# A change to a kernel

A Trainium2 kernel in raw Bass. Each change is traced through the code before it is run; then its result is given, and at the end why.

## The inputs

From the reference program:

~~~python
kernel_name = 'mk_flamingo_gated_d1_seqx_r4_4389c5'
~~~

The reference program's inputs, by name, type and shape:

~~~text
x: float32 [8, 256, 256]
ctx_1024: float32 [8, 256, 256]
mask_BxS2_bf1: bool [8, 256]
mask_BxSxS2_bf1: bool [8, 256, 256]
g_xattn: float32 [1]
g_ffn: float32 [1]
L0_xattn_Wq: float32 [256, 256]
L0_xattn_Wk: float32 [256, 256]
L0_xattn_Wv: float32 [256, 256]
L0_xattn_Wo: float32 [256, 256]
L0_xattn_bo: float32 [256]
L0_ffn_clip_x: float32 [1]
L0_ffn_clip_down: float32 [1]
L0_ffn_w_gate: float32 [704, 256]
L0_ffn_w_up: float32 [704, 256]
L0_ffn_w_down: float32 [256, 704]
~~~

## The kernel

This version passes the check below. Parts that the changes do not touch are left out, as marked.

~~~python
from contextlib import ExitStack
import concourse.bass as bass
from concourse import mybir
P = 128
ALU = mybir.AluOpType
ACT = mybir.ActivationFunctionType
AX = mybir.AxisListType
F32 = mybir.dt.float32
BF16 = mybir.dt.bfloat16
U8 = mybir.dt.uint8
MAGIC = 12582912.0
QMAX = 127.0
MASKED = 1e30
EPS = 1e-5
class Chain:
    def __init__(self, engine, sem):
        self.engine, self.sem, self.base, self.n = engine, sem, 0, 0
    def then(self, instruction):
        instruction.then_inc(self.sem, 1)
        self.n += 1
        return self.base + self.n
    def wait(self):
        self.engine.wait_ge(self.sem, self.base + self.n)
    def step(self, instruction):
        self.then(instruction)
        self.wait()
    def loop(self, i, per_iteration):
        self.before = self.base + self.n
        self.per = per_iteration
        self.base, self.n = self.before + i * per_iteration, 0
    def end(self, iterations):
        assert self.n == self.per, (self.n, self.per)
        self.base, self.n = self.before + iterations * self.per, 0
def flamingo_block(nc, x, ctx_in, mask_rows, mask_full, g_xattn, g_ffn, Wq, Wk, Wv, Wo, bo,
                   clip_x, clip_down, w_gate, w_up, w_down, out):
    B, S, E = x.shape
    I = w_gate.shape[0]
    H = 16
    D = E // H
    EC = E // P
    QC = S // P
    NT = B * QC
    T = B * S
    IC = -(-I // P)
    ILAST = I - (IC - 1) * P
    GROUPS = H // 4
    TERM_GROUPS = ((0, 3, 0), (3, 2, 1), (5, 1, 2))
    HI, MID, LO = (0, 2), (1, 1), (2, 0)
    KR = 6 * D
    KM = KR + 2
    HH = H // 2
    NCH = 4
    CW = T // NCH
    CT = CW // P
    PE_AT = {("pv", 3): H + 1, "max_tr": 1, ("back", 3): H + 3, ("pv", 0): 5, "att_tr": H + 5, "out": H + 7,
             ("pv", 1): 9, "next_max_tr": 9, ("back", 0): 11, ("pv", 2): 13, ("back", 1): 13, ("back", 2): H}
    DVE_AT = {("rec", 0): 12, ("div", 0): 13, ("rec", 1): 14, ("div", 1): 14, ("rec", 2): H, ("div", 2): H + 1,
              ("div", 3): H + 5, ("rec", 3): H + 4, "residual": H + 8, ("stats", 0): H + 10, ("stats", 1): H + 11,
              "means": H + 12, "row_max": H + 15}
    ACT_AT = {("ot", 3): H + 1, "max": 1, ("ot", 0): 7, "att": H + 5, ("ot", 1): 11, "next_max": 9, ("ot", 2): 13}
    POOL_CHUNKS, DVE_CHUNKS = (1, 4), (0, 2, 3, 5)
    SCALE = float(D) ** -0.5
    assert E == 2 * P and S == 2 * P and D == 16 and CW == 512
    scratch = nc.dram_tensor("qk_parts", (B, 2, 3, E, S), BF16).ap()
    x_dram = x.rearrange("b (c p) e -> p (b c) e", p=P)
    ctx_dram = ctx_in.rearrange("b (c p) e -> p (b c) e", p=P)
    out_dram = out.rearrange("b (c p) e -> p (b c) e", p=P)
    with ExitStack() as stack:
        def sb(name, shape, dt=F32):
            return stack.enter_context(nc.sbuf_tensor(name, shape, dt))
        def pb(name, shape, dt=F32):
            return stack.enter_context(nc.psum_tensor(name, shape, dt))
        def sem(name):
            return stack.enter_context(nc.semaphore(name))
        x_rows = sb("x_rows", [P, NT, E])
        w_t = sb("w_t", [P, 4, EC, E])
        v_all = sb("v_all", [P, NT, E])
        v_cur = sb("v_cur", [P, 2, QC, H, 2 * D])
        mask_u8 = sb("mask_u8", [P, NT, S], U8)
# ... lines 80 to 90 left out
        wd_scale = sb("wd_scale", [P, E])
        wd_diag = sb("wd_diag", [P, EC, P])
        neg_max = sb("neg_max", [P, 2, QC, H])
        max_f = sb("max_f", [HH, 2, S])
        max_parts = sb("max_parts", [HH, 2, 2, S], BF16)
        rec = sb("rec", [P, 2, QC, 4])
        stats1 = sb("stats1", [P, 2, QC, 6])
        mv1 = sb("mv1", [P, 2, QC, 2])
        rs1 = sb("rs1", [P, 2, QC])
        newton = sb("newton", [P, 3, QC])
        minus_half = sb("minus_half", [P, QC])
        stats2 = sb("stats2", [P, QC, 6])
        mv2_now = sb("mv2_now", [P, QC, 2])
        mv2 = sb("mv2", [P, NT, 2])
        rs2 = sb("rs2", [P, NT])
        row_max = sb("row_max", [P, NT])
        scal = sb("scal", [P, 24])
        mask_sum = sb("mask_sum", [P, NT])
        mask_all = sb("mask_all", [P, 1])
        full_rows = sb("full_rows", [P, 1], mybir.dt.int32)
        pad_u8 = sb("pad_u8", [NT, P], U8)
        pad_f = sb("pad_f", [NT, P])
        magic = sb("magic", [P, 1])
        minus_masked = sb("minus_masked", [P, 1])
        poison = sb("poison", [P, NT])
        gate_x = sb("gate_x", [P, NT])
        w_amax = sb("w_amax", [P, 2 * IC + EC])
        w_scale = sb("w_scale", [P, 2 * IC + EC])
        w_inv = sb("w_inv", [P, 2 * IC + EC])
        w_scale_x = sb("w_scale_x", [P, 2 * IC])
        h_max = sb("h_max", [P, NCH * IC])
        x_shift = sb("x_shift", [P, NT])
        big = sb("big", [P, IC * T])
        words = 2 * H * S // 2
        q_st = big[:, 0:words].bitcast(BF16).rearrange("p (a h s) -> p a h s", a=2, h=H)
        k_st = big[:, words:2 * words].bitcast(BF16).rearrange("p (a h s) -> p a h s", a=2, h=H)
        ctx_rows = big[:, 2 * words:2 * words + 2 * QC * E].rearrange("p (a c e) -> p a c e", a=2, c=QC)
        p_buf = big[:, 2 * words:2 * words + HH * QC * S].rearrange("p (h c s) -> p h c s", h=HH, c=QC)
        h_all = big[:, :].rearrange("p (c t) -> p c t", c=IC)
        arena = sb("arena", [P, 8192])
        used = [0]
        def part(size, first=False):
            used[0] = size if first else used[0] + size
            assert used[0] <= 8192
            return arena[:, used[0] - size:used[0]]
        w_rows = part(4 * EC * E, True).rearrange("p (w c e) -> p w c e", w=4, c=EC)
        xn = part(2 * QC * E).rearrange("p (a c e) -> p a c e", a=2, c=QC)
        xn_t = part(2 * EC * S).rearrange("p (a n) -> p a n", a=2)
        ctx_t = part(2 * EC * S).rearrange("p (a n) -> p a n", a=2)
        parts = part(2 * 2 * 3 * EC * S // 2).bitcast(BF16).rearrange("p (a w k n) -> p a w k n", a=2, w=2, k=3)
        resid = sb("resid", [P, 2, 2, EC * S])
        o_t = part(2 * S, True).rearrange("p (a s) -> p a s", a=2)
        att = part(2 * QC * E).rearrange("p (a c e) -> p a c e", a=2, c=QC)
        att_t = part(EC * S).rearrange("p (c s) -> p c s", c=EC)
        centred = part(QC * E).rearrange("p (c e) -> p c e", c=QC)
        xq = part(2 * CT * E, True).rearrange("p (a t e) -> p a t e", a=2, t=CT)
        xq_b = part(CT * E // 2).bitcast(BF16).rearrange("p (t e) -> p t e", t=CT)
        xq_t = part(EC * T // 2).bitcast(BF16).rearrange("p (c t) -> p c t", c=EC)
        silu = part(3 * CW).rearrange("p (a t) -> p a t", a=3)
        up_scaled = part(CW)
        h_round = wgu_rows[:].rearrange("p g c e -> p (g c e)").rearrange(
            "p (a c t) -> p a c t", a=CT, c=IC)
        hq = part(IC * T // 2, True).bitcast(BF16).rearrange("p (c t) -> p c t", c=IC)
        bank_a = pb("bank_a", [P, 2, 512])
        bank_b = pb("bank_b", [P, 4, 512])
        bank_o = pb("bank_o", [P, 512])
        bank_m = pb("bank_m", [P, 512])
        spare = (bank_o, bank_m)
        x_in = [sem(f"x_in{p}") for p in range(2)]
        c_in = [sem(f"c_in{p}") for p in range(2)]
        w_in = [sem(f"w_in{w}") for w in range(4)]
        ffn_w_in, mask_in, pad_in, small_in = sem("ffn_w_in"), sem("mask_in"), sem("pad_in"), sem("small_in")
        parts_out = [sem(f"parts_out{p}") for p in range(2)]
        stack_in = [[sem(f"stack_in{p}{h}") for h in range(2)] for p in range(2)]
        max_in = [sem(f"max_in{h}") for h in range(2)]
        stored = sem("stored")
        idents, consts, ones_rows = sem("idents"), sem("consts"), sem("ones_rows")
        w_tr, w_ready = sem("w_tr"), sem("w_ready")
        tanhs, tg_ready = sem("tanhs"), sem("tg_ready")
        mask_ready, pad_ready = sem("mask_ready"), sem("pad_ready")
        gate_ready, carrier = sem("gate_ready"), sem("carrier")
        all_ready, full_counted, full_ready = sem("all_ready"), sem("full_counted"), sem("full_ready")
        stats_done, rstd_done, xn_ready = sem("stats_done"), sem("rstd_done"), sem("xn_ready")
        xt_done, ct_done = sem("xt_done"), sem("ct_done")
        xn_t_ready, ctx_t_ready = sem("xn_t_ready"), sem("ctx_t_ready")
        q_done, k_done, v_done = sem("q_done"), sem("k_done"), sem("v_done")
        hi_done, mid_done, lo_done = sem("hi_done"), sem("mid_done"), sem("lo_done")
        res_done = sem("res_done")
        v_stored = sem("v_stored")
        w_scaled, w_rounded, w_whole = sem("w_scaled"), sem("w_rounded"), sem("w_whole")
        wq_tr, wq_ready = sem("wq_tr"), sem("wq_ready")
        diag_ready, diag_done, wd_scale_ready = sem("diag_ready"), sem("diag_done"), sem("wd_scale_ready")
        a_done, max_done = sem("a_done"), sem("max_done")
        mt_done, mf_done, mp_done = sem("mt_done"), sem("mf_done"), sem("mp_done")
        s_done, exp_done = sem("s_done"), sem("exp_done")
        v_ready = sem("v_ready")
        pv_done, ot_done = sem("pv_done"), sem("ot_done")
        ot_tr, nrm_done = sem("ot_tr"), sem("nrm_done")
        at_tr, at_done = sem("at_tr"), sem("at_done")
        wo_done, x_res_ready, x2_done = sem("wo_done"), sem("x_res_ready"), sem("x2_done")
        means_done, centre_done = sem("means_done"), sem("centre_done")
        row_done = sem("row_done")
        rs2_ready, amax_part, amax_spread, scale_ready = (
            sem("rs2_ready"), sem("amax_part"), sem("amax_spread"), sem("scale_ready"))
        poison_sum, x_over_scale = sem("poison_sum"), sem("x_over_scale")
        xq_ready, xq_tr, xq_t_ready = sem("xq_ready"), sem("xq_tr"), sem("xq_t_ready")
        pool_h_done, up_copied, pool_x = sem("pool_h_done"), sem("up_copied"), sem("pool_x")
        gate_done, up_done, silu_done, h_done = sem("gate_done"), sem("up_done"), sem("silu_done"), sem("h_done")
        pad_zero, h_scale_ready = sem("pad_zero"), sem("h_scale_ready")
        y_rounded, y_free, hq_ready = sem("y_rounded"), sem("y_free"), sem("hq_ready")
        down_done, y_scaled, out_ready = sem("down_done"), sem("y_scaled"), sem("out_ready")
        out_last = sem("out_last")
        dve_chain, pool_chain = sem("dve_chain"), sem("pool_chain")
        G, CLIP, TG, EXPC, SIG = (scal[:, n:n + 2] for n in (0, 2, 4, 6, 8))
        AMAX, S_X, INV_X, HMAX, S_H, INV_H, OUT_S, PSUM_, PALL, TMP, TMP2 = (scal[:, n:n + 1] for n in range(10, 21))
        block = stack.enter_context(nc.Block())
        def tiles(b):
            return slice(QC * b, QC * b + QC) if isinstance(b, int) else bass.ds(b * QC, QC)
        def tile(t):
            return slice(t, t + 1) if isinstance(t, int) else bass.ds(t, 1)
        def at_head(places, h, b, p, first=False, ahead=True):
            return [(what, b - 1, 1 - p) if at >= H else (what, b, p) for what, at in places.items()
                    if at == h + H and not first or at == h and (ahead or "next" not in what)]
        def leftover(places):
            return [what for what, at in sorted(places.items(), key=lambda x: x[1]) if at >= H]
        def w_load(queue, n, w):
            queue.dma_start(w_rows[:, n], w.rearrange("(c p) e -> p c e", p=P)).then_inc(w_in[n], 16)
        def ctx_load(queue, b):
            if b >= 2:
                queue.wait_ge(ct_done, b - 1)
            queue.dma_start(ctx_rows[:, b % 2], ctx_dram[:, tiles(b)]).then_inc(c_in[b % 2], 16)
        def product_free(n, c):
            if c in POOL_CHUNKS:
                return pool_h_done, 2 * n + (c // 3 + 1)
            return h_done, 4 * n + (DVE_CHUNKS.index(c) + 1)
        def alone(engine):
            engine.sem_inc(carrier, 1)
        def pairs(engine, first, last, step):
            with engine.Fori(0, (last - first + 1) // 2) as i:
                step(i * 2 + first, first % 2, i)
                step(i * 2 + (first + 1), 1 - first % 2, i)
        @block.sync
        def _(sp):
            def x_load(b):
                if b >= 2:
                    sp.wait_ge(x_in[b % 2], 16 * (b // 2))
                sp.dma_start(x_rows[:, tiles(b)], x_dram[:, tiles(b)]).then_inc(x_in[b % 2], 16)
            for p in range(2):
                sp.sem_inc(parts_out[p], 16)
            x_load(0)
            w_load(sp, 0, Wq)
            x_load(1)
            ctx_load(sp, 1)
            x_load(2)
            x_load(3)
            ctx_load(sp, 2)
            x_load(4)
            ctx_load(sp, 3)
            for n, v in enumerate((g_xattn, g_ffn, clip_x, clip_down)):
                sp.dma_start(scal[:, n:n + 1], v.partition_broadcast(P)).then_inc(small_in, 16)
            sp.dma_start(tg_bo[:], bo.partition_broadcast(P)).then_inc(small_in, 16)
            sp.dma_start(pad_u8[:], mask_rows.rearrange("b (c p) -> (b c) p", p=P)).then_inc(pad_in, 16)
            for g, w in enumerate((w_gate, w_up)):
                sp.dma_start(wgu_rows[:, g, 0:IC - 1],
                              w[0:(IC - 1) * P].rearrange("(c p) e -> p c e", p=P)).then_inc(ffn_w_in, 16)
                sp.dma_start(wgu_rows[0:ILAST, g, IC - 1], w[(IC - 1) * P:I]).then_inc(ffn_w_in, 16)
            sp.dma_start(wd_rows[:], w_down.rearrange("(c p) i -> p c i", p=P)).then_inc(ffn_w_in, 16)
            for b in range(5, B):
                x_load(b)
            w_load(sp, 3, Wo)
            def stack_load(b, p, half):
                h = slice(HH * half, HH * half + HH)
                parts_of = [scratch[tile(b), w].rearrange("a k (d h) s -> (a k d) h s", h=H) for w in range(2)]
                done = stack_in[p][half]
                for at, n, k in TERM_GROUPS:
                    sp.dma_start(q_st[at * D:(at + n) * D, p, h], parts_of[0][0:n * D, h]).then_inc(done, 16)
                    sp.dma_start(k_st[at * D:(at + n) * D, p, h], parts_of[1][k * D:(k + n) * D, h]
                                 ).then_inc(done, 16)
            def max_rows(b, p, half):
                sp.wait_ge(mp_done, 2 * b + half + 1)
                for k in range(2):
                    sp.dma_start(q_st[KR + k:KR + k + 1, p, HH * half:HH * half + HH],
                                 max_parts[:, half, k]).then_inc(max_in[half], 16)
            for b in range(B):
                if b == 6:
                    max_rows(0, 0, 0)
                sp.wait_ge(mid_done, 2 * b + 2)
                sp.wait_ge(lo_done, 2 * b + 2)
                sp.dma_start(scratch[b].rearrange("w k (c p) s -> p (w k c) s", p=P),
                             parts[:, b % 2].rearrange("p w k (c s) -> p (w k c) s", c=EC)
                             ).then_inc(parts_out[b % 2], 16)
                if b + 4 < B:
                    ctx_load(sp, b + 4)
                if 1 <= b <= 4:
                    first, half = divmod(b - 1, 2)
                    sp.wait_ge(parts_out[first], 32)
                    stack_load(first, first, half)
            for p in range(2):
                sp.wait_ge(parts_out[p], 16 + 16 * B // 2)
            def step(b, p, i=None, ahead=True, after=True):
                max_rows(b, p, 1)
                if after:
                    sp.wait_ge(s_done, H * b + HH)
                    stack_load(b + 2, p, 0)
                if ahead:
                    max_rows(b + 1, 1 - p, 0)
                if after:
                    sp.wait_ge(s_done, H * b + H)
                    stack_load(b + 2, p, 1)
            step(0, 0)
            step(1, 1)
            pairs(sp, 2, 5, step)
            step(6, 0, after=False)
            step(7, 1, ahead=False, after=False)
            with sp.Fori(0, B - 1) as b:
                sp.wait_ge(out_ready, b + 1)
                sp.dma_start(out_dram[:, tiles(b)], x_rows[:, tiles(b)]).then_inc(stored, 16)
            sp.wait_ge(out_last, 1)
            sp.dma_start(out_dram[:, tiles(B - 1)], x_rows[:, tiles(B - 1)]).then_inc(stored, 16)
            sp.wait_ge(stored, 16 * B)
        @block.gpsimd
        def _(pool):
            chain = Chain(pool, pool_chain)
            pool.memset(ident_f[:], 0.0).then_inc(idents, 1)
            pool.memset(ident_b[:], 0.0).then_inc(idents, 1)
            pool.wait_ge(idents, 2)
            for m in (ident_f, ident_b):
                pool.affine_select(out=m[:], in_=m[:], compare_op=ALU.not_equal, fill=1.0, base=0,
                                   pattern=[[-1, P]], channel_multiplier=1).then_inc(idents, 1)
            chain.step(pool.memset(minus_half[:], -0.5))
            pool.sem_inc(rs2_ready, 1)
            pool.memset(wd_t[ILAST:P, IC - 1], 0.0).then_inc(pad_zero, 1)
            pool.wait_ge(pad_zero, 1)
            def rstd(y, var, v, t, out):
                alone(pool)
                chain.step(pool.tensor_scalar(v, var, EPS, None, ALU.add))
                chain.step(pool.tensor_tensor(y, v, minus_half[:], ALU.pow))
                chain.step(pool.tensor_tensor(t, v, y, ALU.mult))
                chain.step(pool.tensor_tensor(v, t, y, ALU.mult))
                alone(pool)
                chain.step(pool.tensor_scalar(t, v, -0.5, 1.5, ALU.mult, ALU.add))
                alone(pool)
                return pool.tensor_tensor(out, y, t, ALU.mult)
            def project_rstd(b, p, i=None):
                pool.wait_ge(stats_done, b + 1)
                rstd(rs1[:, p], mv1[:, p, :, 1], newton[:, 0], newton[:, 1], rs1[:, p]).then_inc(rstd_done, 1)
            def lo_parts(b, p):
                for w in range(2):
                    pool.wait_ge(mid_done, 2 * b + w + 1)
                    pool.tensor_tensor(parts[:, p, w, LO[w]], resid[:, p, w], parts[:, p, w, MID[w]],
                                       ALU.subtract).then_inc(lo_done, 1)
            def project(b, p, i=None):
                project_rstd(b + 3, 1 - p)
                lo_parts(b, p)
            for b in range(3):
                project_rstd(b, b % 2)
            pool.wait_ge(rstd_done, 3)
            pool.memset(k_st[KR:KM].rearrange("r a h s -> r (a h s)").bitcast(mybir.dt.uint32), 0x3F803F80
                        ).then_inc(ones_rows, 1)
            pool.wait_ge(ones_rows, 1)
            with pool.Fori(0, 2) as i:
                chain.loop(i, 10)
                project(i * 2, 0)
                project(i * 2 + 1, 1)
            chain.end(2)
            def v_copy(b, p):
                alone(pool)
                pool.tensor_copy(v_cur[:, p, :, :, 0:D],
                                 v_all[:, tiles(b)].rearrange("p c (h d) -> p c h d", h=H)).then_inc(v_ready, 1)
            def max_split(b, half):
                pool.wait_ge(mf_done, 2 * b + half + 1)
                alone(pool)
                chain.step(pool.tensor_copy(max_parts[:, half, 0], max_f[:, half]))
                pool.tensor_tensor(max_parts[:, half, 1], max_f[:, half], max_parts[:, half, 0],
                                   ALU.subtract).then_inc(mp_done, 1)
            def second_norm(b, centre=True):
                pool.wait_ge(means_done, b + 1)
                alone(pool)
                if centre:
                    pool.tensor_tensor(centred[:], x_rows[:, tiles(b)],
                                       mv2_now[:, :, 0:1].to_broadcast([P, QC, E]), ALU.subtract
                                       ).then_inc(centre_done, 1)
                alone(pool)
                chain.step(pool.tensor_copy(mv2[:, tiles(b)], mv2_now[:]))
                rstd(newton[:, 2], mv2_now[:, :, 1], newton[:, 0], newton[:, 1], rs2[:, tiles(b)]).then_inc(rs2_ready, 1)
            def step(b, p, i=None, first=False, ahead=True):
                if not first:
                    pool.wait_ge(max_in[1], 32 * b)
                max_split(b, 1)
                pool.tensor_tensor(x_rows[:, tiles(b)], x_rows[:, tiles(b)],
                                   tg_bo[:].unsqueeze(1).to_broadcast([P, QC, E]), ALU.add
                                   ).then_inc(x_res_ready, 1)
                if ahead:
                    if not first:
                        pool.wait_ge(pv_done, GROUPS * b)
                    v_copy(b + 1, 1 - p)
                    pool.wait_ge(max_in[0], 32 * (b + 1))
                    max_split(b + 1, 0)
                if not first:
                    second_norm(b - 1)
            project(4, 0)
            lo_parts(5, 1)
            max_split(0, 0)
            lo_parts(6, 0)
            lo_parts(7, 1)
            pool.wait_ge(v_stored, B + 1)
            pool.wait_ge(consts, 1)
            v_copy(0, 0)
            pool.wait_ge(tg_ready, 1)
            step(0, 0, first=True)
            with pool.Fori(0, 3) as i:
                chain.loop(i, 16)
                step(i * 2 + 1, 1)
                step(i * 2 + 2, 0)
            chain.end(3)
            step(7, 1, ahead=False)
            second_norm(B - 1, centre=False)
            pool.wait_ge(rs2_ready, B + 1)
            pool.wait_ge(pv_done, GROUPS * B)
            pool.memset(h_all[ILAST:P, IC - 1], 0.0).then_inc(pad_zero, 1)
            pool.wait_ge(pad_zero, 2)
            def over_scale(n, tiles_of):
                for t in tiles_of:
                    i = n * CT + t
                    done = pool.tensor_scalar(xq[:, n % 2, t], x_rows[:, i], mv2[:, i, 0:1], rs2[:, i:i + 1],
                                              ALU.subtract, ALU.mult)
                done.then_inc(pool_x, 1)
            pool.wait_ge(scale_ready, 1)
            pool.wait_ge(xq_ready, 1)
            over_scale(2, (0, 1))
            over_scale(2, (2, 3))
            for n in range(NCH):
                for m, c in enumerate(POOL_CHUNKS):
                    pool.wait_ge(silu_done, n * IC + c + 4)
                    pool.wait_ge(up_copied, 2 * n + m + 1)
                    pool.tensor_tensor(h_all[:, c, n * CW:(n + 1) * CW], up_scaled[:], silu[:, 1], ALU.mult
                                       ).then_inc(pool_h_done, 1)
                    if n == 0:
                        pool.wait_ge(xq_ready, 2)
                        over_scale(3, (2 * m, 2 * m + 1))
            with pool.Fori(0, B - 1) as b:
                pool.wait_ge(y_scaled, b + 5)
                pool.tensor_tensor(x_rows[:, tiles(b)], x_rows[:, tiles(b)], v_all[:, tiles(b)], ALU.add
                                   ).then_inc(out_ready, 1)
        @block.scalar
        def _(act):
            ctx_load(act, 0)
            w_load(act, 1, Wk)
            w_load(act, 2, Wv)
            act.dma_start(mask_u8[:], mask_full.rearrange("b (c p) s -> p (b c) s", p=P)).then_inc(mask_in, 16)
            act.sem_inc(silu_done, 3)
            def weight_copy(n):
                act.wait_ge(w_tr, n + 1)
                src = spare[n % 2][:].rearrange("p (c f) -> p c f", c=EC)
                if n < 2:
                    for c in range(EC):
                        done = act.activation(w_t[:, n, c].rearrange("p (d h) -> p d h", d=D),
                                              src[:, c].rearrange("p (h d) -> p d h", d=D), ACT.Copy)
                else:
                    done = act.activation(w_t[:, n], src, ACT.Copy)
                done.then_inc(w_ready, 1)
            def xt_copy(b, p):
                act.wait_ge(xt_done, b + 1)
                act.activation(xn_t[:, p], bank_b[:, p], ACT.Copy).then_inc(xn_t_ready, 1)
            def project(b, p, j, ahead=True, pieces=(0, 0, 0)):
                for w, done in enumerate((q_done, k_done)):
                    act.wait_ge(done, b + 1)
                    if w == 0:
                        act.wait_ge(parts_out[p], 16 * j + 16)
                    act.activation(parts[:, p, w, HI[w]], bank_a[:, w], ACT.Copy).then_inc(hi_done, 1)
                    if w == 0:
                        round_weights(pieces[0], pieces[1])
                for w in range(2):
                    act.wait_ge(res_done, 2 * b + w + 3)
                    act.activation(parts[:, p, w, MID[w]], resid[:, p, w], ACT.Copy).then_inc(mid_done, 1)
                    if w == 0:
                        act.wait_ge(v_done, b + 1)
                        act.activation(v_all[:, tiles(b)], bank_o[:].rearrange("p (c e) -> p c e", c=QC), ACT.Copy
                                       ).then_inc(v_stored, 1)
                if ahead:
                    xt_copy(b + 2, p)
                round_weights(pieces[1], pieces[2])
            for n in range(2):
                weight_copy(n)
            xt_copy(0, 0)
            weight_copy(2)
            xt_copy(1, 1)
            act.wait_ge(consts, 3)
            def max_copy(b, half, start=False):
                act.wait_ge(mt_done, 2 * b + half + 1)
                if not start:
                    act.wait_ge(mp_done, 2 * b + half - 1)
                act.activation(max_f[:, half], bank_m[0:HH, 0:S], ACT.Copy).then_inc(mf_done, 1)
            weight_pieces = [(wgu_rows[0:r, g, c], g * IC + c, r) for g in range(2) for c in range(IC)
                             for r in [P if c < IC - 1 else ILAST]]
            weight_pieces += [(wd_rows[:, c], 2 * IC + c, P) for c in range(EC)]
            def round_weights(first, last):
                if last > first:
                    act.wait_ge(w_scaled, 1)
                for rows, n, r in weight_pieces[first:last]:
                    act.activation(rows, rows, ACT.Identity, scale=w_inv[0:r, n:n + 1], bias=magic[0:r]
                                   ).then_inc(w_rounded, 1)
            def mask_biases(b):
                act.wait_ge(mask_in, 16)
                t = bass.ds(b * (2 * QC), 2 * QC)
                act.activation(mask_bias[:, t], mask_u8[:, t], ACT.Identity, scale=MASKED, bias=minus_masked[:]
                               ).then_inc(mask_ready, 1)
            def project_and_mask(b, p, j):
                project(b, p, j)
                mask_biases(b)
            pairs(act, 0, 3, project_and_mask)
            act.wait_ge(small_in, 80)
            act.activation(TG, G, ACT.Tanh).then_inc(tanhs, 1)
            act.activation(EXPC, CLIP, ACT.Exp, scale=-1.0).then_inc(tanhs, 1)
            weight_copy(3)
            project(4, 0, 2)
            act.wait_ge(ffn_w_in, 80)
            project(5, 1, 2, pieces=(0, 3, 5))
            max_copy(0, 0, True)
            project(6, 0, 3, ahead=False, pieces=(5, 8, 10))
            project(7, 1, 3, ahead=False, pieces=(10, 12, 14))
            def exp(b, h, start):
                act.wait_ge(s_done, H * b + h + 1)
                if not (start and h < HH):
                    act.wait_ge(pv_done, GROUPS * b + h // 4 - 1)
                act.activation(p_buf[:, h % HH], bank_a[:, h % 2].rearrange("p (c s) -> p c s", c=QC), ACT.Exp,
                               scale=SCALE).then_inc(exp_done, 1)
            def ot_copy(b, g, start=False):
                act.wait_ge(pv_done, GROUPS * b + g + 1)
                if not start:
                    act.wait_ge(ot_tr, GROUPS * b + g - 1)
                act.activation(o_t[:, g % 2], bank_o[:, 0:S], ACT.Copy).then_inc(ot_done, 1)
            def att_copy(b):
                act.wait_ge(at_tr, b + 1)
                act.activation(att_t[:], bank_m[:].rearrange("p (c s) -> p c s", c=EC), ACT.Copy
                               ).then_inc(at_done, 1)
            def ffn_weights(n):
                act.wait_ge(wq_tr, n + 1)
                bank = bank_b[:, n % 2].bitcast(BF16)
                if n < 6:
                    g, c = n // 3, 2 * (n % 3)
                    w = min(2 * P, I - c * P)
                    act.activation(wgu_t[:, g, :, c * P:c * P + w],
                                   bank[:, 0:2 * EC * P].rearrange("p (k f) -> p k f", k=EC)[:, :, 0:w],
                                   ACT.Copy).then_inc(wq_ready, 1)
                elif n < 9:
                    c = 2 * (n - 6)
                    w = 2 if n < 8 else 1
                    act.activation(wd_t[:, c:c + w], bank[:, 0:w * E].rearrange("p (c e) -> p c e", c=w),
                                   ACT.Copy).then_inc(wq_ready, 1)
                else:
                    act.activation(wd_t[0:ILAST, IC - 1], bank[0:ILAST, 0:E], ACT.Copy).then_inc(wq_ready, 1)
            def other(what, b, start=False):
                if what == "max":
                    max_copy(b, 1, start)
                elif what == "next_max":
                    max_copy(b + 1, 0)
                elif what == "att":
                    att_copy(b)
                else:
                    ot_copy(b, what[1], start and what[1] < 2)
            def step(b, p, i=None, first=False, ahead=True):
                for h in range(H):
                    exp(b, h, first)
                    for what, of, _ in at_head(ACT_AT, h, b, p, first, ahead):
                        other(what, of, first)
                    if not ahead and h >= HH:
                        ffn_weights(h - HH)
# ... lines 559 to 566 left out
            act.activation(scal[:, 21:22], magic[:], ACT.Silu)
            act.wait_ge(scale_ready, 1)
            def xq_copy(n):
                act.wait_ge(xq_tr, n + 1)
                act.activation(xq_t[:, :, bass.ds(n * CW, CW)],
                               bank_m[:].bitcast(BF16).rearrange("p (k t) -> p k t", k=EC), ACT.Copy
                               ).then_inc(xq_t_ready, 1)
# ... lines 574 to 587 left out
            for t in range(CT):
                done = act.activation(xq[:, 1, t], x_rows[:, CT + t], ACT.Identity, scale=rs2[:, CT + t:CT + t + 1],
                                      bias=x_shift[:, CT + t:CT + t + 1])
            done.then_inc(x_over_scale, 1)
            xq_copy(0)
            with act.Fori(0, NCH - 1) as n:
                silus(n)
            silus(3, copy=False)
            act.wait_ge(h_scale_ready, 1)
            with act.Fori(0, NCH) as n:
                for q in range(CT):
                    t = n * CT + q
# ... lines 600 to 603 left out
        def _(dve):
# ... lines 605 to 608 left out
            dve.memset(ones_f[:], 1.0).then_inc(consts, 1)
            for s, n in ((res_done, 2), (v_stored, 1), (h_done, 2), (pool_h_done, 1), (y_free, CT), (y_scaled, 4)):
                dve.sem_inc(s, n)
            def stats(b, p, j):
                dve.wait_ge(x_in[p], j * 16 + 16)
                alone(dve)
                for c in range(QC):
                    chain.then(dve.bn_stats(stats1[:, p, c], x_rows[:, tile(b * QC + c)]))
                chain.wait()
                alone(dve)
                for c in range(QC):
                    done = dve.bn_aggr(mv1[:, p, c], stats1[:, p, c])
                done.then_inc(stats_done, 1)
            def normalise(b, p):
                dve.wait_ge(rstd_done, b + 1)
                for c in range(QC):
                    done = dve.tensor_scalar(xn[:, p, c], x_rows[:, tile(b * QC + c)].squeeze(1),
                                             mv1[:, p, c, 0:1], rs1[:, p, c:c + 1], ALU.subtract, ALU.mult)
                done.then_inc(xn_ready, 1)
            def ctx_copy(b, p):
                dve.wait_ge(ct_done, b + 1)
                dve.tensor_copy(ctx_t[:, p], bank_b[:, 2 + p]).then_inc(ctx_t_ready, 1)
            def maxima(b, p, h, bank):
                dve.wait_ge(a_done, H * b + h + 1)
                dve.tensor_reduce(neg_max[:, p, :, h], bank.rearrange("p (c s) -> p c s", c=QC),
                                  axis=AX.X, op=ALU.max, negate=True).then_inc(max_done, 1)
# ... lines 635 to 651 left out
            def mask_sums(n):
                dve.wait_ge(mask_in, 16)
                t = bass.ds(n * (NT // 4), NT // 4)
                chain.then(dve.tensor_reduce(mask_sum[:, t], mask_u8[:, t], axis=AX.X, op=ALU.add))
            def weight_amax(g):
                dve.wait_ge(ffn_w_in, 80)
                chain.then(dve.tensor_reduce(w_amax[:, bass.ds(g * IC, IC - 1)], wgu_rows[:, tile(g), 0:IC - 1].squeeze(1),
                                             axis=AX.X, op=ALU.max, apply_absolute_value=True))
                chain.then(dve.tensor_reduce(w_amax[0:ILAST, bass.ds(g * IC + (IC - 1), 1)],
                                             wgu_rows[0:ILAST, tile(g), IC - 1].squeeze(1),
                                             axis=AX.X, op=ALU.max, apply_absolute_value=True))
# ... lines 663 to 670 left out
            ctx_copy(1, 1)
            with dve.Fori(0, 2) as i:
                chain.loop(i, 8)
                project(i * 2, 0, i)
# ... lines 675 to 689 left out
            dve.tensor_scalar(tg_bo[:], tg_bo[:], TG[:, 0:1], None, ALU.mult).then_inc(tg_ready, 1)
            chain.step(dve.tensor_scalar(EXPC, EXPC, 1.0, None, ALU.add))
            chain.then(dve.reciprocal(SIG, EXPC))
            dve.wait_ge(full_counted, 1)
            chain.step(dve.tensor_tensor(poison[:], mask_sum[:], bank_o[:, 0:NT], ALU.min))
            chain.step(dve.reciprocal(poison[:], poison[:]))
            chain.step(dve.tensor_scalar(poison[:], poison[:], 0.0, None, ALU.mult))
            dve.tensor_reduce(PSUM_, poison[:], axis=AX.X, op=ALU.add).then_inc(poison_sum, 1)
            dve.tensor_scalar(gate_x[:], poison[:], TG[:, 0:1], None, ALU.add).then_inc(gate_ready, 1)
            dve.tensor_copy(full_rows[:], bank_o[:, NT:NT + 1]).then_inc(full_ready, 1)
            project(6, 0, 3, xs=False, st=False, heads=range(8, 12))
            project(7, 1, 3, xs=False, st=False, heads=range(12, 16))
            rows = bank_m[:, 0:QC * P].rearrange("p (c h x) -> p c h x", c=QC, h=4)
            def reciprocals(b, g):
                dve.wait_ge(ot_tr, GROUPS * b + g + 1)
                chain.then(dve.reciprocal(rec[:, g % 2], rows[:, :, :, D]))
            def divide(b, p, g):
                chain.wait()
                dve.tensor_tensor(att[:, p, :, 4 * D * g:4 * D * (g + 1)].rearrange("p c (h d) -> p c h d", h=4),
                                  rows[:, :, :, 0:D],
                                  rec[:, g % 2].unsqueeze(3).to_broadcast([P, QC, 4, D]), ALU.mult
                                  ).then_inc(nrm_done, 1)
            def residual(b):
                dve.wait_ge(x_res_ready, b + 1)
                dve.wait_ge(wo_done, b + 1)
                for c in range(QC):
                    t = tile(b * QC + c)
                    done = dve.scalar_tensor_tensor(x_rows[:, t].squeeze(1), bank_m[:, c * E:(c + 1) * E],
                                                    gate_x[:, t], x_rows[:, t].squeeze(1), ALU.mult, ALU.add)
                done.then_inc(x2_done, 1)
            def row_stats(b, c):
                dve.wait_ge(x2_done, b + 1)
                alone(dve)
                chain.then(dve.bn_stats(stats2[:, c], x_rows[:, tile(b * QC + c)]))
            def row_means(b):
                chain.wait()
                dve.wait_ge(rs2_ready, b + 1)
                alone(dve)
                for c in range(QC):
                    done = dve.bn_aggr(mv2_now[:, c], stats2[:, c])
                done.then_inc(means_done, 1)
            def row_maxima(b):
                if isinstance(b, int) and b == B - 1:
                    dve.wait_ge(means_done, B)
                    for c in range(QC):
                        done = dve.tensor_scalar(centred[:, c], x_rows[:, b * QC + c], mv2_now[:, c, 0:1], None,
                                                 ALU.subtract)
                    done.then_inc(centre_done, 1)
                dve.wait_ge(centre_done, b + 1)
                dve.tensor_reduce(row_max[:, tiles(b)], centred[:], axis=AX.X, op=ALU.max, apply_absolute_value=True
                                  ).then_inc(row_done, 1)
            def whole_weights(u):
                ranges = ((wgu_b[:, :, 0:IC - 1], wgu_rows[:, :, 0:IC - 1]),
                          (wgu_b[0:ILAST, :, IC - 1], wgu_rows[0:ILAST, :, IC - 1]), (wd_b[:], wd_rows[:]))
                if u == 0:
                    dve.wait_ge(w_rounded, 2 * IC + EC)
                    for whole, rounded in ranges:
                        chain.then(dve.tensor_scalar(whole, rounded, -MAGIC, None, ALU.add))
                if u == 2:
                    chain.wait()
# ... lines 750 to 770 left out
            def step(b, p, first=False, ahead=True):
                for h in range(H):
                    for what, of, q in at_head(DVE_AT, h, b, p, first):
                        other(what, of, q)
                    if ahead:
                        maxima(b + 1, 1 - p, h, bank_b[:, h % 4])
                    elif h % 2:
                        whole_weights(h // 2)
            step(0, 0, first=True)
            with dve.Fori(0, 3) as i:
                chain.loop(i, 12)
                step(i * 2 + 1, 1)
# ... lines 783 to 787 left out
            dve.wait_ge(diag_done, 1)
            chain.step(dve.tensor_reduce(PALL, bank_o[:, E:E + P], axis=AX.X, op=ALU.add))
            chain.then(dve.tensor_tensor(SIG[:, 0:1], SIG[:, 0:1], PALL, ALU.add))
            dve.tensor_copy(wd_scale[:], bank_o[:, 0:E]).then_inc(wd_scale_ready, 1)
            dve.wait_ge(rs2_ready, B + 1)
# ... lines 793 to 795 left out
            def quant_scale(amax, sigmoid, scale, inverse):
                chain.step(dve.tensor_scalar(scale, amax, sigmoid, 1.0 / QMAX, ALU.mult, ALU.mult))
                chain.step(dve.reciprocal(inverse, scale))
# ... lines 799 to 801 left out
            chain.step(dve.tensor_scalar(rs2[:], rs2[:], INV_X, None, ALU.mult))
            dve.scalar_tensor_tensor(x_shift[:], mv2[:, :, 0], -1.0, rs2[:], ALU.mult, ALU.mult).then_inc(scale_ready, 1)
            def quantise(n, a):
                dve.wait_ge(xq_tr, n)
                if isinstance(n, int):
                    dve.wait_ge(x_over_scale, 1)
                else:
                    dve.wait_ge(pool_x, n * 2 - 2)
                chain.then(dve.tensor_scalar(xq_b[:], xq[:, tile(a)].squeeze(1), MAGIC, MAGIC, ALU.add, ALU.subtract))
            def clip():
                chain.wait()
                dve.tensor_scalar(xq_b[:], xq_b[:], QMAX, -QMAX - 1, ALU.min, ALU.max).then_inc(xq_ready, 1)
            for t in range(CT):
                chain.then(dve.tensor_scalar(xq[:, 0, t], x_rows[:, t], mv2[:, t, 0:1], rs2[:, t:t + 1],
                                             ALU.subtract, ALU.mult))
            chain.wait()
            chain.then(dve.tensor_scalar(xq_b[:], xq[:, 0], MAGIC, MAGIC, ALU.add, ALU.subtract))
            chain.then(dve.tensor_scalar(w_scale_x[:], w_scale[:, 0:2 * IC], S_X, None, ALU.mult))
            clip()
# ... lines 821 to 824 left out
            def h_maximum(n, c):
                r, u = (P if c < IC - 1 else ILAST), n * IC + c
                if c in POOL_CHUNKS:
                    dve.wait_ge(pool_h_done, 2 * n + c // 3 + 2)
                else:
                    dve.wait_ge(h_done, 4 * n + DVE_CHUNKS.index(c) + 3)
                chain.then(dve.tensor_reduce(h_max[0:r, tile(u)], h_all[0:r, c, bass.ds(n * CW, CW)], axis=AX.X, op=ALU.max,
                                             apply_absolute_value=True))
            def products(n, ahead=False):
# ... lines 834 to 847 left out
                h_maximum(n, 4)
            with dve.Fori(0, 2) as n:
                chain.loop(n, IC + 1)
                products(n, ahead=True)
# ... lines 852 to 862 left out
            def whole(b):
                def round_tile(i):
                    dve.wait_ge(y_rounded, i + 1)
                    dve.tensor_scalar(hq[:, :, i * P:(i + 1) * P], h_round[:, i % CT], -MAGIC, None, ALU.add
                                      ).then_inc(y_free, 1)
                def clip_tile(i):
                    t = slice(i * P, (i + 1) * P)
                    dve.wait_ge(y_free, i + CT + 1)
                    dve.tensor_scalar(hq[:, :, t], hq[:, :, t], QMAX, -QMAX - 1, ALU.min, ALU.max
                                      ).then_inc(hq_ready, 1)
# ... lines 873 to 880 left out
            def scale_down(b):
                if b == 0:
                    chain.wait()
                dve.wait_ge(down_done, b + 1)
                dve.tensor_tensor(v_all[:, tiles(b)], bank_b[:, b % 4].rearrange("p (c e) -> p c e", c=QC),
                                  wd_scale[:].unsqueeze(1).to_broadcast([P, QC, E]), ALU.mult
                                  ).then_inc(y_scaled, 1)
            for b in range(B):
                whole(b)
# ... lines 890 to 892 left out
            scale_down(B - 1)
            dve.wait_ge(y_scaled, B + 4)
            dve.tensor_tensor(x_rows[:, tiles(B - 1)], x_rows[:, tiles(B - 1)], v_all[:, tiles(B - 1)], ALU.add
                              ).then_inc(out_last, 1)
        @block.tensor
        def _(pe):
            mm, tr = nc.tensor.matmul, nc.tensor.transpose
            pe.wait_ge(idents, 4)
            def weight_tr(n):
                pe.wait_ge(w_in[n], 16)
                for k in range(EC):
                    for f in range(EC):
                        done = tr(spare[n % 2][:, k * E + f * P:k * E + (f + 1) * P],
                                  w_rows[:, n, f, k * P:(k + 1) * P], ident_f[:])
                done.then_inc(w_tr, 1)
# ... lines 908 to 920 left out
            def max_tr(b, p, half, used):
                pe.wait_ge(*used)
                pe.wait_ge(max_done, H * b + HH * (half + 1))
                for c in range(QC):
                    done = tr(bank_m[0:HH, c * P:(c + 1) * P], neg_max[:, p, c, HH * half:HH * (half + 1)],
                              ident_f[:])
                done.then_inc(mt_done, 1)
                return mf_done, 2 * b + half + 1
# ... lines 929 to 975 left out
            pe.wait_ge(w_ready, 3)
            with pe.Fori(0, 2) as i:
                project(i * 2, 0, i)
                project(i * 2 + 1, 1, i)
# ... lines 980 to 1014 left out
            def attend(masked):
                def scores_for_max(b, p, j, h):
                    if h % HH == 0:
                        pe.wait_ge(stack_in[p][h // HH], 96 * j + 96)
                    pe.wait_ge(max_done, H * b + h - 3)
                    for c in range(QC):
                        to = bank_b[:, h % 4, c * S:(c + 1) * S]
                        done = mm(to, q_st[0:KR, p, h, c * P:(c + 1) * P], k_st[0:KR, p, h], start=True,
                                  stop=not masked)
                        if masked:
                            done = mm(to, ident_b[:], mask_bias[:, tile(b * QC + c)].squeeze(1), start=False, stop=True)
                    done.then_inc(a_done, 1)
# ... lines 1027 to 1040 left out
                def product_with_v(b, p, g, start=False):
                    if g == 0:
                        pe.wait_ge(v_ready, b + 1)
                    pe.wait_ge(exp_done, H * b + 4 * g + 4)
                    if not start:
                        pe.wait_ge(ot_done, GROUPS * b + g)
                    for k in range(QC):
                        for n in range(4):
                            h = 4 * g + n
                            done = mm(bank_o[n * 2 * D:(n + 1) * 2 * D, 0:S], v_cur[:, p, k, h],
                                      p_buf[:, h % HH, k], start=(k == 0), stop=(k == QC - 1))
                    done.then_inc(pv_done, 1)
                def back_tr(b, g, used):
                    pe.wait_ge(*used)
                    pe.wait_ge(ot_done, GROUPS * b + g + 1)
                    for c in range(QC):
                        done = tr(bank_m[:, c * P:(c + 1) * P], o_t[:, g % 2, c * P:(c + 1) * P], ident_f[:])
                    done.then_inc(ot_tr, 1)
                    return nrm_done, GROUPS * b + g + 1
                def att_tr(b, p, used):
                    pe.wait_ge(*used)
                    for f in range(EC):
                        for c in range(QC):
                            done = tr(bank_m[:, f * S + c * P:f * S + (c + 1) * P],
                                      att[:, p, c, f * P:(f + 1) * P], ident_f[:])
                    done.then_inc(at_tr, 1)
                    return at_done, b + 1
                def project_out(b, used):
                    pe.wait_ge(*used)
                    pe.wait_ge(at_done, b + 1)
                    for c in range(QC):
                        for f in range(EC):
                            done = mm(bank_m[:, c * E:(c + 1) * E], att_t[:, f, c * P:(c + 1) * P], w_t[:, 3, f],
                                      start=(f == 0), stop=(f == EC - 1))
                    done.then_inc(wo_done, 1)
                    return x2_done, b + 1
                def other(what, b, p, used, start=False):
                    if what == "max_tr":
# ... lines 1079 to 1089 left out
                def step(b, p, j, used, first=False, ahead=True):
                    for h in range(H):
                        scores_for_exp(b, p, h, first)
                        if ahead:
                            scores_for_max(b + 1, 1 - p, j + p, h)
                        for what, of, q in at_head(PE_AT, h, b, p, first, ahead):
                            used = other(what, of, q, used, first)
                        if not ahead and h >= H // 2:
                            ffn_weights(h - H // 2)
                    return used
                def last_used(b):
                    at, what = max((at, what) for what, at in PE_AT.items() if what[0] == "back" and at < H)
                    return nrm_done, GROUPS * (b - 1) + what[1] + 1
                pe.wait_ge(res_done, 2 * B + 2)
                pe.wait_ge(v_stored, B + 1)
                used = step(0, 0, 0, (mf_done, 1), first=True)
                with pe.Fori(0, 3) as i:
                    b = i * 2 + 1
                    used = step(b, 1, i, last_used(b))
# ... lines 1109 to 1117 left out
            full = pe.value_load(full_rows[0:1, 0:1], min_val=0, max_val=P * S)
            with pe.If(full == P * S):
                used = attend(False)
            with pe.Else():
                attend(True)
            pe.wait_ge(*used)
            def spread(to, column):
                return tr(to, column.to_broadcast([P, P]), ident_f[:])
# ... lines 1126 to 1133 left out
            def xq_transpose(n):
                pe.wait_ge(xq_ready, n + 1)
                bank = bank_m[:].bitcast(BF16)
                for k in range(EC):
                    for t in range(CT):
                        done = tr(bank[:, k * CW + t * P:k * CW + (t + 1) * P], xq_b[:, t, k * P:(k + 1) * P],
                                  ident_b[:])
                done.then_inc(xq_tr, 1)
            xq_transpose(0)
            up_banks = (bank_b[:, 3], bank_a[:, 0], bank_a[:, 1])
            def gate_up(n, ahead=True):
                pe.wait_ge(xq_t_ready, n + 1)
                for c in range(IC):
# ... lines 1147 to 1156 left out
                    if ahead and c == 2:
                        xq_transpose(n + 1)
            with pe.Fori(0, NCH - 1) as n:
                gate_up(n)
            gate_up(NCH - 1, ahead=False)
            pe.wait_ge(amax_part, 2)
            spread(bank_m[:, 0:P], TMP2).then_inc(amax_spread, 1)
            def down(n, p, i=None):
                for q in range(2):
                    b = n * 2 + q
                    pe.wait_ge(y_scaled, b + 1)
                    for c in range(QC):
                        pe.wait_ge(hq_ready, b * QC + c + 1)
                        for f in range(IC):
                            last = mm(bank_b[:, 2 * p + q, c * E:(c + 1) * E],
                                      hq[:, f, bass.ds(b * S + c * P, P)], wd_t[:, f],
                                      start=(f == 0), stop=(f == IC - 1))
                    last.then_inc(down_done, 1)
            pe.wait_ge(pad_zero, 2)
            pairs(pe, 0, 3, down)
_INS = ['x', 'ctx_1024', 'mask_BxS2_bf1', 'mask_BxSxS2_bf1', 'g_xattn', 'g_ffn', 'L0_xattn_Wq', 'L0_xattn_Wk',
        'L0_xattn_Wv', 'L0_xattn_Wo', 'L0_xattn_bo', 'L0_ffn_clip_x', 'L0_ffn_clip_down', 'L0_ffn_w_gate',
        'L0_ffn_w_up', 'L0_ffn_w_down']
def kernel(**inputs):
    import numpy as _np
    import concourse.bacc as _bacc
    from concourse import mybir as _mybir
    from concourse.bass_utils import run_bass_kernel_spmd as _run
    nc = _bacc.Bacc("TRN2", target_bir_lowering=False, num_devices=1)
    arrays, args = {}, []
    for name in _INS:
# ... lines 1188 to 1191 left out
        args.append(nc.dram_tensor(f"in_{name}", a.shape, _mybir.dt.from_np(a.dtype), kind="ExternalInput").ap())
    shape = inputs['x'].shape
    out = nc.dram_tensor("out_0", shape, _mybir.dt.float32, kind="ExternalOutput").ap()
# ... lines 1195 to 1198 left out
~~~

## The check

Each version is built for the chip and then run in the instruction-level simulator with its race detector on. The run must end, and the outputs must be finite and agree with the reference within bounds. A version can fail by a data race, a semaphore race, a deadlock, NaN or inf, wrong values, a read of memory that it has not written, or a refusal by the build. The simulator fills memory that was never written with NaN and refuses most reads of bytes that still belong to an earlier tile.

## Change 1, to the kernel above

~~~diff
--- before.py
+++ after.py
@@ -198,7 +198,7 @@
         gate_done, up_done, silu_done, h_done = sem("gate_done"), sem("up_done"), sem("silu_done"), sem("h_done")
         pad_zero, h_scale_ready = sem("pad_zero"), sem("h_scale_ready")
         y_rounded, y_free, hq_ready = sem("y_rounded"), sem("y_free"), sem("hq_ready")
-        down_done, y_scaled, out_ready = sem("down_done"), sem("y_scaled"), sem("out_ready")
+        down_done, y_scaled, x2_stored = sem("down_done"), sem("y_scaled"), sem("x2_stored")
         out_last = sem("out_last")
         dve_chain, pool_chain = sem("dve_chain"), sem("pool_chain")
         G, CLIP, TG, EXPC, SIG = (scal[:, n:n + 2] for n in (0, 2, 4, 6, 8))
@@ -302,9 +302,10 @@
             pairs(sp, 2, 5, step)
             step(6, 0, after=False)
             step(7, 1, ahead=False, after=False)
-            with sp.Fori(0, B - 1) as b:
-                sp.wait_ge(out_ready, b + 1)
-                sp.dma_start(out_dram[:, tiles(b)], x_rows[:, tiles(b)]).then_inc(stored, 16)
+            sp.wait_ge(scale_ready, 1)
+            for b in range(B - 1):
+                sp.wait_ge(x2_done, b + 1)
+                sp.dma_start(out_dram[:, tiles(b)], x_rows[:, tiles(b)]).then_inc(x2_stored, 16)
             sp.wait_ge(out_last, 1)
             sp.dma_start(out_dram[:, tiles(B - 1)], x_rows[:, tiles(B - 1)]).then_inc(stored, 16)
             sp.wait_ge(stored, 16 * B)
@@ -428,10 +429,10 @@
                     if n == 0:
                         pool.wait_ge(xq_ready, 2)
                         over_scale(3, (2 * m, 2 * m + 1))
-            with pool.Fori(0, B - 1) as b:
+            pool.wait_ge(x2_stored, 16 * (B - 1))
+            for b in range(B - 1):
                 pool.wait_ge(y_scaled, b + 5)
-                pool.tensor_tensor(x_rows[:, tiles(b)], x_rows[:, tiles(b)], v_all[:, tiles(b)], ALU.add
-                                   ).then_inc(out_ready, 1)
+                pool.dma_start(out_dram[:, tiles(b)], v_all[:, tiles(b)], accum_op=ALU.add).then_inc(stored, 16)
         @block.scalar
         def _(act):
             ctx_load(act, 0)
~~~

### Trace

1. The diff, hunk by hunk.
 - Declarations: `out_ready` becomes `x2_stored`, and the number of semaphores is unchanged.
 - SP tail: the `Fori` over `out_ready` goes. In its place come `wait_ge(scale_ready, 1)`, then for b = 0..6 `wait_ge(x2_done, b + 1)` and a store of `x_rows[:, tiles(b)]` to `out_dram`, adding 16 to `x2_stored`.
 - Pool tail: the `Fori` of adds into `x_rows` goes. In its place come `wait_ge(x2_stored, 16 * (B - 1))`, then for b = 0..6 `wait_ge(y_scaled, b + 5)` and an accumulating DMA of `v_all[:, tiles(b)]` into `out_dram`, adding 16 to `stored`.

2. Sizes. `CW = T // NCH` is asserted as 512, so T = 2048. S is 256, so B = 8, QC = 2 and NT = 16. Each store is [128, 2, 256] fp32, with 1024-byte runs in DRAM. b = 0 takes slots 0..1, b = 3 takes 6..7, b = 6 takes 12..13. The last batch keeps slots 14..15.

3. Is the stored `x_rows` tile final? Its writers are the x_load DMA, Pool's add of `tg_bo` (`x_res_ready`), and DVE's `residual`, ending in `done.then_inc(x2_done, 1)`. `residual(b)` waits for `x_res_ready` at b + 1 and `wo_done` at b + 1. It runs once per batch in order, so `x2_done` reaches 1 after batch 0, 4 after batch 3 and 7 after batch 6. SP waits for exactly those values. The increment hangs on the c = 1 instruction; the Trainium skill gives VectorE a strict FIFO queue. SP also waits for `scale_ready`, which DVE raises only after the row statistics, each of which waited for `x2_done`, and after the rs2 chain. The stored bytes are complete x2.

4. Can anything write those slots while the stores read them? Pool's old add was the only printed late writer of slots 0..13, and it is removed. DVE's closing add writes `tiles(B - 1)`, slots 14..15. `over_scale`, the ACT pass into `xq` and DVE's first quantisation only read `x_rows`. Readers beside a reading DMA do not conflict. No write meets the new stores.

5. Does x2 reach DRAM before the accumulates touch it? An accumulating DMA reads its destination and writes it later, and the Trainium skill's DMA page warns that neither a queue nor an engine orders dependent DMAs; only the full completion count does. Seven stores add 7 × 16 = 112 to `x2_stored`. Pool waits for 16 × 7 = 112, the total, so partial counts from several stores cannot meet it early. Every x2 byte has landed before the first accumulate starts, and DRAM there is written before it is read.

6. Is `v_all` ready, and does it stay so? DVE starts `y_scaled` with `sem_inc` of 4, then `scale_down(b)` adds 1: batch 0 gives 5, batch 3 gives 8, batch 6 gives 11. Pool waits for b + 5, that is 5, 8, 11. Each `scale_down` writes its own `tiles(b)`, so batch 4 does not overwrite batch 0. The old v contents in `v_all` were last read by `v_copy` on Pool, long before. The accumulates read settled data, and nothing printed writes it afterwards.

7. Do two accumulates or a plain store overlap in DRAM? Slots (b c) are disjoint for distinct b. The last plain store covers batch 7, which no accumulate names. Within one DMA each element is named once: p, c and e all have non-zero steps. Nothing is added twice or lost.

8. Operand rules. The Trainium skill assigns accumulation during DMA to descriptors made by GpSimd, and Pool issues it. Source and destination are fp32, so no cast arises. Both ends are SBUF and DRAM, never PSUM. Partition stepping is in dim 0 of the SBUF side. Each DMA has about 256 runs, roughly 16 per engine, and seven give about 112 per engine. The skill mentions an overflow of the Pool descriptor scratch for complex patterns, but these are long plain runs. A refusal has no printed support.

9. Does the final wait still cover all output? `stored` receives 7 × 16 from Pool's accumulates and 16 from SP's last store: 128. `sp.wait_ge(stored, 16 * B)` asks for 128. The two sources may finish in any order, even interleaved, but only the full total meets the wait. So a mixture of GpSimd- and SP-issued increments cannot release it early; the skill states no ban on such a mixture, though it is new on this semaphore.

10. Is there a cycle? SP reaches its new waits after `step(7, 1, ...)`, whose `max_rows` needs only attention work. `scale_ready` comes from DVE and needs no output store. The seven stores then run without Pool. Pool reaches its `x2_stored` wait after its last `POOL_CHUNKS` product, so DVE and PE are not held before that. Afterwards the printed Pool lines wait only for `y_scaled`, produced by DVE from `down_done`. `out_last` needs `y_scaled` 12 and no Pool result. The printed lines hold no circle. Had `whole` or the left-out lines around it used `out_ready`, that name would now be missing; the printed uses are all removed, and the rest is not guessed.

11. Waits lost with the removed blocks: SP's `out_ready` (b + 1) protected the sum that Pool wrote, and that sum no longer exists in SBUF for batches 0..6. Pool's `y_scaled` wait is kept. The loops become Python loops with integer slices, which the integer branch of `tiles` handles. No chain count is involved, since neither block used `chain`.

12. Values: the output was x2 + v in fp32, and it is now x2 stored then increased by v in fp32, the same two addends with one addition. A poisoned or masked value travels through either addend as before.

13. Weighing: no fault follows from the printed lines. The riskiest new access is the read-modify-write of `out_dram` on Pool's queue over bytes that SP's queue wrote; `pool.wait_ge(x2_stored, 16 * (B - 1))` closes it at the full count of 112. A small doubt remains over `stored` taking increments from two kinds of queue. The forecast is a pass.

Verdict before the run: it passes the check (chance of passing: 82 in 100).

### Result

The version failed with a semaphore race.

~~~text
SemaphoreRace: SP (I-363) increments semaphore 120:stored from 112 to 128 and is not ordered after Pool (I-5755)'s wait for it >= 112, which can be met by Pool (I-852) (incremented it to 16), Pool (I-854) (incremented it to 32), Pool (I-856) (incremented it to 48), Pool (I-858) (incremented it to 64), Pool (I-860) (incremented it to 80), Pool (I-862) (incremented it to 96), Pool (I-864) (incremented it to 112) and also by Pool (I-854) (incremented it to 32), Pool (I-856) (incremented it to 48), Pool (I-858) (incremented it to 64), Pool (I-860) (incremented it to 80), Pool (I-862) (incremented it to 96), Pool (I-864) (incremented it to 112) and this update: on hardware the wait may pass after either.
~~~

## Trying a fix

The message sets SP's increment of `stored` from 112 to 128 against a Pool wait for at least 112. No printed Pool line waits on `stored`; I-5755 is likely a closing wait for Pool's own seven DMAs, since 7 × 16 = 112. Change 1 made those accumulates add to `stored`, which SP's last store also raises. That store follows `out_last`, hence DVE's final add, and nothing orders it after Pool's wait or the seven increments. Its 16 could replace the first accumulate's 16, the substitution the message lists. Step 9 counted only SP's wait for 128. A repair must keep SP's increment off the semaphore that Pool counts. A separate one for the accumulates does this without delaying either side. `x2_stored` is raised only by SP, to exactly the 112 waited for.

~~~diff
--- before.py
+++ after.py
@@ -200,5 +200,5 @@
         y_rounded, y_free, hq_ready = sem("y_rounded"), sem("y_free"), sem("hq_ready")
         down_done, y_scaled, x2_stored = sem("down_done"), sem("y_scaled"), sem("x2_stored")
-        out_last = sem("out_last")
+        out_last, y_added = sem("out_last"), sem("y_added")
         dve_chain, pool_chain = sem("dve_chain"), sem("pool_chain")
         G, CLIP, TG, EXPC, SIG = (scal[:, n:n + 2] for n in (0, 2, 4, 6, 8))
@@ -309,5 +309,6 @@
             sp.wait_ge(out_last, 1)
             sp.dma_start(out_dram[:, tiles(B - 1)], x_rows[:, tiles(B - 1)]).then_inc(stored, 16)
-            sp.wait_ge(stored, 16 * B)
+            sp.wait_ge(stored, 16)
+            sp.wait_ge(y_added, 16 * (B - 1))
         @block.gpsimd
         def _(pool):
@@ -433,5 +434,5 @@
             for b in range(B - 1):
                 pool.wait_ge(y_scaled, b + 5)
-                pool.dma_start(out_dram[:, tiles(b)], v_all[:, tiles(b)], accum_op=ALU.add).then_inc(stored, 16)
+                pool.dma_start(out_dram[:, tiles(b)], v_all[:, tiles(b)], accum_op=ALU.add).then_inc(y_added, 16)
         @block.scalar
         def _(act):
~~~

Pool alone raises `y_added`, to 112, so its wait and SP's both need every increment. SP alone raises `stored`, to 16, and waits for that full count, so all eight output pieces stay covered. One more semaphore is needed; `stored` is number 120 and about 84 follow it, which leaves room below 256. The remaining risk is a fault in the accumulating DMAs that the first message hid. It seems small, so a pass is expected. Chance of passing: 88 in 100.

The patched version passed the check.

The pass confirms that separate counters remove the race while the stores and accumulates stay as the change made them; nothing shows what the unprinted Pool wait is for, and no chip ran the patched version. That this wait moved to `y_added` with the accumulates is an inference: no printed line or message shows it in the patched version. It cures the fault, adds no order and gives up nothing but one semaphore.

## Why change 1 failed

The rule that decides the case is the race detector's. An increment that a wait did not count is safe if it is ordered after that wait, or after the increments that the wait counted. SP's last store met neither condition. Before the change only SP's stores raised `stored`, and the only printed wait on it was SP's own for the full total.

On a chip (not run) that Pool wait could pass with one accumulate unfinished; the DMA page of the Trainium skill warns of this for transfers sharing a semaphore. SP's `wait_ge(stored, 16 * B)` still needs all 128, so the output is likely complete. What the unprinted wait guards is unknown, so harm is unclear.

The trace in hindsight. Step 9 went wrong: "The two sources may finish in any order, even interleaved, but only the full total meets the wait." That is true of SP's wait for 128, but it was taken as the only wait on `stored`. It also wrote that "the skill states no ban on such a mixture". The DMA page does advise one semaphore per in-flight slot, because increments of one transfer can fill another's count.

The printed lines showed both issuers, with only `out_last` before SP's store. Step 13 named this doubt and then set it aside. The patched version leaves the rest of the plan as it was.

Step 3 also leaned on VectorE's FIFO queue to claim that the c = 0 result is complete. Neither run blamed that place.

To carry over. When a change makes a second engine raise a semaphore, look at every wait on it for less than the full total. Each increment that such a wait does not count is safe from this race if it is ordered after the wait, or after the increments that the wait counts; separate semaphores also settle it. A final wait for the full sum does not make smaller totals on a shared semaphore unambiguous.
